# A change to a kernel

A Trainium2 kernel in raw Bass. Each change is traced through the code before it is run; then its result is given, and at the end why.

## The inputs

The reference program's inputs, by name, type and shape:

~~~text
x: float32 [16, 256, 320]
ctx_2048: float32 [16, 256, 512]
fside_S_0: float32 [256]
L0_xattn_Wq: float32 [320, 320]
L0_xattn_Wk: float32 [512, 320]
L0_xattn_Wv: float32 [512, 320]
L0_xattn_Wk_ip: float32 [512, 320]
L0_xattn_Wv_ip: float32 [512, 320]
L0_xattn_Wout: float32 [320, 320]
L0_xattn_bout: float32 [320]
L1_xattn_W_q: float32 [320, 320]
L1_xattn_W_k: float32 [512, 320]
L1_xattn_W_v: float32 [512, 320]
L1_xattn_W_k_ip: float32 [512, 320]
L1_xattn_W_v_ip: float32 [512, 320]
L1_xattn_W_out: float32 [320, 320]
L1_xattn_b_out: float32 [320]
~~~

## The kernel

This version passes the check below. Parts that the changes do not touch are left out, as marked.

~~~python
from contextlib import ExitStack
import concourse.bass as bass
from concourse import mybir
F32 = mybir.dt.float32
BF16 = mybir.dt.bfloat16
ALU = mybir.AluOpType
ACT = mybir.ActivationFunctionType
AX = mybir.AxisListType
B, S, C, CD, H, D = 16, 256, 320, 512, 20, 16
T = 256
HG = 4
SLOT = 32
CC = [(0, 107), (107, 107), (214, 106)]
MT = [(0, 128), (128, 128), (256, 64)]
KC = CD // 128
Q_PARTS = (0, 0, 0, 1, 1, 2)
K_PARTS = (0, 1, 2, 0, 1, 0)
KQ = 16 * len(Q_PARTS)
NATK = KQ
TRK = KQ + 4
LEAD = 11
SCALE = float(D) ** -0.5
EPS = 1e-12
class Plan:
    ENGINES = ("sync", "gpsimd", "scalar", "vector", "tensor")
    def __init__(self, per):
        self.ops = {e: [] for e in self.ENGINES}
        self.count, self.at, self.seen = {}, {}, {e: {} for e in self.ENGINES}
        self.period, self.per = -1, per
        self.starts = {}
    def start(self, period):
        self.period = period
        self.starts[period] = dict(self.count)
    def op(self, eng, fn, need=(), done=None, step=1):
        waits = []
        for label in need:
            if label is None:
                continue
            if label not in self.at:
                idx = label[1][0] if isinstance(label[1], tuple) else label[1]
                assert idx < 0, label
                continue
            kind, value = self.at[label]
            if self.seen[eng].get(kind, 0) < value:
                self.seen[eng][kind] = value
                waits.append((kind, value))
        if done is not None:
            kind, idx = done
            self.count[kind] = self.count.get(kind, 0) + step
            self.at[done] = (kind, self.count[kind])
            self.at[(kind.rstrip("01"), idx)] = (kind, self.count[kind])
            done = kind
        self.ops[eng].append((self.period, tuple(waits), fn, done, step))
    def same(self, p, q, grow):
        for e in self.ENGINES:
            a = [o for o in self.ops[e] if o[0] == p]
            b = [o for o in self.ops[e] if o[0] == q]
            if len(a) != len(b):
                return False
            for x, y in zip(a, b):
                if x[3] != y[3] or [w[0] for w in x[1]] != [w[0] for w in y[1]]:
                    return False
                if any(v + (q - p) * grow.get(k, 0) != w for (k, v), (_, w) in zip(x[1], y[1])):
                    return False
        return True
    def emit(self, nc, ctx):
        last = max(self.starts)
        first = None
        for f in range(1, last):
            grow = {k: self.starts[f + 1].get(k, 0) - self.starts[f].get(k, 0) for k in self.count}
            ends = [p for p in range(f + 1, last) if all(self.same(f, q, grow) for q in range(f + 1, p + 1))]
            if ends:
                first, end = f, ends[-1]
                break
        assert first is not None and end - first >= 4, (first, last)
        sems = {k: ctx.enter_context(nc.semaphore("s_" + k)) for k in self.count}
        block = ctx.enter_context(nc.Block())
        def run(eng, period, i):
            for p, waits, fn, done, step in self.ops[eng[0]]:
                if p != period:
                    continue
                for k, v in waits:
                    eng[1].wait_ge(sems[k], v if i is None else v + i * grow[k])
                ins = fn(eng[1], (lambda b: b) if i is None else (lambda b: b + i * self.per))
                if done is not None:
                    ins.then_inc(sems[done], step)
        def program(name, e):
            for p in range(-1, first):
                run((name, e), p, None)
            if any(o[0] == first for o in self.ops[name]):
                with e.Fori(0, end - first + 1) as i:
                    run((name, e), first, i)
            for p in range(end + 1, last + 2):
                run((name, e), p, None)
        @block.sync
        def _(e):
            program("sync", e)
            for k, v in self.count.items():
                if k.startswith("store"):
                    e.wait_ge(sems[k], v)
        @block.gpsimd
        def _(e):
            program("gpsimd", e)
        @block.scalar
        def _(e):
            program("scalar", e)
        @block.vector
        def _(e):
            program("vector", e)
        @block.tensor
        def _(e):
            program("tensor", e)
def xattn_layer(nc, ctx, first_layer, x_nat, x_t, ctx_t, mask, wq, wk, wv, wki, wvi, wout, bias,
                ident_h, sel_h, kmask_h, vmask_h, parts_h, y_nat, y_t):
    NT = 77 if first_layer else T - 4
    NI = T - NT
    L0 = first_layer
    def sb(name, shape, dt=F32):
        return ctx.enter_context(nc.sbuf_tensor(name + ("_0" if L0 else "_1"), shape, dt))
    def bank(name):
        return ctx.enter_context(nc.psum_tensor(name + ("_0" if L0 else "_1"), [128, 512], F32))
    WQ = sb("WQ", [128, 3, C])
    WO = sb("WO", [128, 3, C])
    WK, WKI, WV, WVI = (sb(n, [128, KC, C]) for n in ("WK", "WKI", "WV", "WVI"))
    BIAS = sb("BIAS", [128, C])
    IDENT = sb("IDENT", [128, 128])
    MASK = sb("MASK", [128, 2])
    XT = sb("XT", [128, 2, 3, S])
    CT = sb("CT", [128, 2, KC, T])
    XN = sb("XN", [128, 2, 2, C])
    QKF = sb("QKF", [128, 3, 2 * S])
    RES = sb("RES", [128, 2 * S])
    PARTS = sb("PARTS", [128, 3, 3, 2 * S], BF16)
    QS = sb("QS", [TRK, 2, H, S], BF16)
    KS = sb("KS", [TRK, 2, H, T], BF16)
    MX = sb("MX", [128, 2, 2, 8])
    NH = sb("NH", [8, 2, 2, S], BF16)
    NP = 8
    P = sb("P", [128, NP, 2 * S])
    PVS = sb("PVS", [128, 2 * S])
    ON = sb("ON", [128, 2, 2, 2, H * SLOT])
    HS = sb("HS", [128, 2, C])
    HT = sb("HT", [128, 3, S])
    Y = sb("Y", [128, 2, C])
    XB = sb("XB", [128, 2, C])
    R1 = sb("R1", [128, 2, 2, H])
    VB = sb("VB", [128, 2, 2, H, SLOT])
    if L0:
        VA = sb("VA", [NT, 2, H, SLOT])
        CZ = sb("CZ", [128, KC, 128])
        IPONE = sb("IPONE", [128, H])
        G0 = sb("G0", [NT, T])
        TPM = sb("TPM", [128, 4, 2])
        TP = sb("TP", [128, 2, NT])
        TPN = sb("TPN", [128, 2, NT])
        TPT = sb("TPT", [NT, S])
        SN = sb("SN", [128, 2, 2, NI])
        ST = sb("ST", [128, 2, 2 * S])
        TMP = sb("TMP", [128, 2, 2, NI])
        TA = sb("TA", [128, 2, 2 * S])
        YT = sb("YT", [128, 3, S])
    else:
        GL = sb("GL", [128, 2, 3, 128])
        E21 = sb("E21", [128, SLOT])
        ONES = sb("ONES", [128, 128])
        ZP = sb("ZP", [128, NP, 2 * S])
        SQ = sb("SQ", [128, KC, 4])
        CIP = sb("CIP", [128, KC, 80])
        RN = sb("RN", [128, 3, 4])
        RNI = sb("RNI", [128, 2, 4])
        KMASK = sb("KMASK", [128, 8, 4])
        KBD = sb("KBD", [128, 3, 8, 4])
        VMASK = sb("VMASK", [80, C])
        VIP = sb("VIP", [80, 2, C])
        SC = sb("SC", [128, 2, 2, 80])
        HALF = sb("HALF", [128, 2, H])
        NRM = sb("NRM", [128, 4, 2, H])
        FU = sb("FU", [128, 6, 2, 80])
        FM = sb("FM", [128, 4, 2, H])
        PT = sb("PT", [80, S])
    NAT = [bank(f"NAT{k}") for k in range(2)]
    TR = [bank(f"TR{k}") for k in range(2)]
    PV = bank("PV")
    n_misc = 3 if L0 else 2
    MISC = [bank(f"MISC{k}") for k in range(n_misc)]
    if not L0:
        GP = bank("GP")
    pl = Plan(2)
    op = pl.op
    qk_bank = {}
    misc_state = {"n": 0, "last": [None] * n_misc}
    def misc():
        k = misc_state["n"] % n_misc
        misc_state["n"] += 1
        return k, misc_state["last"][k]
    def free_after(k, label):
        misc_state["last"][k] = label
    def setup():
        n_w = 0
        def load(dst, src):
            op("sync", lambda e, bx: e.dma_start(dst, src), done=("w", 0), step=16)
        for c, (c0, cn) in enumerate(CC):
            load(WQ[0:cn, c, :], wq[c0:c0 + cn, :])
            load(WO[0:cn, c, :], wout[c0:c0 + cn, :])
        for w_sb, w_dr in ((WK, wk), (WKI, wki), (WV, wv), (WVI, wvi)):
            load(w_sb[:, :, :], w_dr.rearrange("(k p) n -> p k n", p=128))
        load(BIAS[:, :], bias)
        load(IDENT[:, :], ident_h)
        load(MASK[:, :], mask)
        for par in range(2):
            load(KS[KQ:TRK, par, :, :], sel_h)
        if not L0:
            load(KMASK[:, :, :], kmask_h)
            load(VMASK[:, :], vmask_h)
        ms = lambda ap, v: op("vector", lambda e, bx: e.memset(ap, v), done=("init", 0))
        ms(QS[KQ:TRK, :, :, :], 0.0)
        ms(VB[:, :, :, :, :], 0.0)
        if L0:
            ms(VA[:, :, :, :], 0.0)
            op("vector", lambda e, bx: e.memset(VA[:, :, :, D:D + 1], 1.0), need=[("init", 0)], done=("init", 0))
            ms(G0[:, :], 0.0)
            ms(CZ[:, :, :], 0.0)
            load(IPONE[:, :], vmask_h)
            op("vector", lambda e, bx: e.tensor_copy(VB[:, :, 0, :, D], IPONE[:, :].unsqueeze(1).broadcast_to([128, 2, H])),
               need=[("w", 0), ("init", 0)], done=("init", 0))
            op("vector", lambda e, bx: e.memset(VB[:, :, 1, :, D:D + 1], 1.0), need=[("init", 0)], done=("init", 0))
        else:
            ms(KS[0:KQ, :, :, NT:T], 0.0)
            ms(GL[:, :, :, :], 0.0)
            ms(E21[:, :], 0.0)
            ms(ONES[:, :], 1.0)
            ms(HALF[:, :, :], 0.5)
            ms(KBD[:, :, :, :], 0.0)
            op("vector", lambda e, bx: e.memset(E21[:, 21:22], 1.0), need=[("init", 0)], done=("init", 0))
            op("vector", lambda e, bx: e.memset(VB[:, :, 0, :, D:D + 1], 1.0), done=("init", 0))
            op("vector", lambda e, bx: e.memset(VB[0:NT - 128, :, 1, :, D:D + 1], 1.0), done=("init", 0))
        op("tensor", lambda e, bx: e.transpose(MISC[0][:, 0:128], IDENT[:, :], IDENT[:, :]),
           need=[("w", 0), ("init", 0)], done=("warm", 0))
    READY = [("w", 0), ("init", 0)]
    def loads(b):
        p = b % 2
        for c, (c0, cn) in enumerate(CC):
            op("sync", lambda e, bx, c=c, c0=c0, cn=cn: e.dma_start(XT[0:cn, p, c, :], x_t[bx(b), c0:c0 + cn, :]),
               need=[("qk", (b - 2, 2))], done=(f"ld{p}", b), step=16)
        op("sync", lambda e, bx: e.dma_start(CT[:, p, :, :], ctx_t[bx(b)].rearrange("(k q) t -> q k t", q=128)),
           need=[("ctlast", b - 2), ("ctpool", b - 2)], done=(f"ld{p}", b), step=16)
    def load_residual(b):
        p = b % 2
        op("sync", lambda e, bx: e.dma_start(XN[:, p, :, :], x_nat[bx(b)].rearrange("(a q) c -> q a c", q=128)),
           need=[("xb", b - 2)], done=(f"xn{p}", b), step=16)
    def group(out, pairs, need, done=None):
        for n, (lhs, rhs) in enumerate(pairs):
            op("tensor", lambda e, bx, n=n, lhs=lhs, rhs=rhs: e.matmul(
                out, lhs, rhs, start=(n == 0), stop=(n == len(pairs) - 1)),
               need=need if n == 0 else (), done=done if n == len(pairs) - 1 else None)
    def project_q(b, m):
        p, (m0, mn) = b % 2, MT[m]
        qk_bank[m], last = misc()
        group(MISC[qk_bank[m]][0:mn, 0:S], [(WQ[0:cn, c, m0:m0 + mn], XT[0:cn, p, c, :]) for c, (_, cn) in enumerate(CC)],
              READY + [("ld", b), last])
        free_after(qk_bank[m], ("qkh", (b, m)))
    def project_k(b, m):
        p, (m0, mn), k = b % 2, MT[m], qk_bank[m]
        group(MISC[k][0:mn, S:S + NT], [(WK[:, c, m0:m0 + mn], CT[:, p, c, 0:NT]) for c in range(KC)], ())
        group(MISC[k][0:mn, S + NT:S + T], [(WKI[:, c, m0:m0 + mn], CT[:, p, c, NT:T]) for c in range(KC)], (),
              ("qk", (b, m)))
        op("scalar", lambda e, bx: e.copy(QKF[0:mn, m, :], MISC[k][0:mn, :]),
           need=[("qk", (b, m)), ("parts", (b - 1, m)), ("qkfread", b - 1)], done=("qkf", (b, m)))
        op("scalar", lambda e, bx: e.copy(PARTS[0:mn, m, 0, :], MISC[k][0:mn, :]),
           need=[("spill", b - 1)], done=("qkh", (b, m)))
        op("gpsimd", lambda e, bx: e.tensor_tensor(RES[0:mn, :], QKF[0:mn, m, :], PARTS[0:mn, m, 0, :], ALU.subtract),
           need=[("qkh", (b, m)), ("parts", (b, m - 1) if m else (b - 1, 2))], done=("split", (b, m)))
    def split_rest(b, m):
        mn = MT[m][1]
        op("scalar", lambda e, bx: e.copy(PARTS[0:mn, m, 1, :], RES[0:mn, :]), need=[("split", (b, m))], done=("split2", (b, m)))
        op("gpsimd", lambda e, bx: e.tensor_tensor(PARTS[0:mn, m, 2, :], RES[0:mn, :], PARTS[0:mn, m, 1, :], ALU.subtract),
           need=[("split2", (b, m))], done=("parts", (b, m)))
    def spill_parts(b):
        p = b % 2
        for m, (m0, mn) in enumerate(MT):
            for qk in range(2):
                op("sync", lambda e, bx, m=m, m0=m0, mn=mn, qk=qk: e.dma_start(
                    parts_h[p, qk, :, m0:m0 + mn, :].rearrange("j r t -> r j t"),
                    PARTS[0:mn, m, :, qk * S:(qk + 1) * S]),
                   need=[("parts", (b, m)), ("stack", b - 2)], done=("spill", b), step=16)
    def stack_parts(b):
        p = b % 2
        for r in range(len(Q_PARTS)):
            for qk, dst, parts, n in ((0, QS, Q_PARTS, S), (1, KS, K_PARTS, T if L0 else NT)):
                op("sync", lambda e, bx, r=r, qk=qk, dst=dst, parts=parts, n=n: e.dma_start(
                    dst[16 * r:16 * r + 16, p, :, 0:n],
                    parts_h[p, qk, parts[r], :, 0:n].rearrange("(h d) t -> d h t", d=D)),
                   need=[("spill", b), ("trans", 20 * (b - 2) + 19)] + READY, done=(f"stack{p}", b), step=16)
    def project_v(b, which):
        p = b % 2
        k, last = misc()
        tag = ("vmm", (b, which))
        need = READY + [("ld", b), last] + ([("cz", b)] if L0 else [])
# ... lines 299 to 310 left out
        src = MISC[k][0:n, 0:C].rearrange("p (h d) -> p h d", d=D)
# ... lines 312 to 316 left out
    def clear_text(b):
        op("gpsimd", lambda e, bx: e.tensor_copy(CZ[:, :, NT:128], CT[:, b % 2, :, NT:128]),
           need=READY + [("ld", b), ("ctlast", b - 1)], done=("cz", b))
        pl.at[("ctpool", b)] = pl.at[("cz", b)]
# ... lines 321 to 342 left out
    def gram_text_ip(b):
        k, last = misc()
        group(MISC[k][0:NT, 0:NI], [(CT[:, b % 2, c, 0:NT], CT[:, b % 2, c, NT:T]) for c in range(KC)],
              READY + [("ld", b), last], ("g0", b))
        op("scalar", lambda e, bx: e.mul(G0[:, NT:T], MISC[k][0:NT, 0:NI], 0.5),
           need=[("g0", b), ("stmm", b - 1)] + READY, done=("g0s", b))
        free_after(k, ("g0s", b))
    def probs_t(b):
        k, last = misc()
        for a in range(2):
            op("tensor", lambda e, bx, a=a: e.transpose(MISC[k][0:NT, a * 128:(a + 1) * 128], TPN[:, a, :], IDENT[:, :]),
               need=[("tpn", b), last], done=("tpt", b))
        op("scalar", lambda e, bx: e.copy(TPT[:, :], MISC[k][0:NT, 0:S]), need=[("tpt", b), ("stmm", b - 1)], done=("tpts", b))
        free_after(k, ("tpts", b))
    def sem_natural(b):
        k, last = misc()
        for a in range(2):
            group(MISC[k][:, a * NI:(a + 1) * NI], [(TPT[:, a * 128:(a + 1) * 128], G0[:, NT:T])],
                  [("tpts", b), ("g0s", b), last], ("snmm", b))
        op("scalar", lambda e, bx: e.copy(SN[:, b % 2, :, :], MISC[k][:, 0:2 * NI].rearrange("p (a t) -> p a t", a=2)),
           need=[("snmm", b), ("max", 20 * (b - 2) + 19)], done=("sn", b))
        free_after(k, ("sn", b))
    def sem_transposed(b):
        k, last = misc()
        for a in range(2):
            group(MISC[k][:, a * S:(a + 1) * S], [(G0[:, a * 128:(a + 1) * 128], TPT[:, :])], [last], ("stmm", b))
        op("scalar", lambda e, bx: e.copy(ST[:, b % 2, :], MISC[k][:, :]),
           need=[("stmm", b), ("sadd", 20 * (b - 2) + 19)], done=("st", b))
        free_after(k, ("st", b))
    def gram(b, which):
        p = b % 2
        k, last = misc()
        need = READY + [("ld", b), last]
        if which == 0:
            group(MISC[k][:, 0:128], [(CT[:, p, c, 0:128], CT[:, p, c, 0:128]) for c in range(KC)], need)
            group(MISC[k][:, 128:132], [(CT[:, p, c, 0:128], CT[:, p, c, NT:T]) for c in range(KC)], (), ("gr", (b, 0)))
            jobs = [(GL[:, p, 0, :], MISC[k][:, 0:128], 1.0)]
            n, c0, tt = 128, 128, 0
        else:
            n, c0, tt = NT - 128, NT, 1
            group(MISC[k][0:n, 0:T], [(CT[:, p, c, 128:NT], CT[:, p, c, :]) for c in range(KC)], need, ("gr", (b, 1)))
            jobs = [(GL[0:n, p, 1, :], MISC[k][0:n, 0:128], 2.0), (GL[0:n, p, 2, 0:n], MISC[k][0:n, 128:NT], 1.0)]
        for dst, src, f in jobs:
            op("scalar", lambda e, bx, dst=dst, src=src, f=f: e.mul(dst, src, f),
               need=[("gr", (b, which)), ("gpmm", 20 * (b - 2) + 19)] + READY, done=("gl", b))
        op("scalar", lambda e, bx: e.copy(VB[0:n, p, tt, :, D + 1:D + 5],
                                          MISC[k][0:n, c0:c0 + 4].unsqueeze(1).broadcast_to([n, H, 4])),
           need=[("pv", (b - 2, 4))], done=("gl", b))
        pl.at[("gl", (b, which))] = pl.at[("gl", b)]
        free_after(k, ("gl", (b, which)))
    def ip_copies(b):
        p = b % 2
        ipc = CT[:, p, :, NT:T]
        op("gpsimd", lambda e, bx: e.tensor_tensor(SQ[:, :, :], ipc, ipc, ALU.mult),
           need=READY + [("ld", b), ("rnmm", b - 1)], done=("cip", b))
        op("gpsimd", lambda e, bx: e.tensor_copy(CIP[:, :, :].rearrange("p k (h n) -> p k h n", n=4),
                                                 ipc.unsqueeze(2).broadcast_to([128, KC, H, 4])),
           need=[("vipmm", b - 1)], done=("cip", b))
        pl.at[("ctpool", b)] = pl.at[("cip", b)]
    def ip_values(b):
        k, last = misc()
        group(MISC[k][0:80, 0:C], [(CIP[:, c, :], WVI[:, c, :]) for c in range(KC)], [("cip", b), last], ("vipmm", b))
        op("vector", lambda e, bx: e.tensor_tensor(VIP[:, b % 2, :], MISC[k][0:80, 0:C], VMASK[:, :], ALU.mult),
           need=READY + [("vipmm", b), ("ipmm", (b - 2, 1))], done=("vip", b))
        free_after(k, ("vip", b))
    def ip_norms(b):
        k, last = misc()
        group(MISC[k][:, 0:4], [(ONES[:, :], SQ[:, c, :]) for c in range(KC)], [("cip", b), last], ("rnmm", b))
        op("vector", lambda e, bx: e.tensor_copy(RN[:, 0, :], MISC[k][:, 0:4]), need=[("rnmm", b), ("rn", (b - 1, 1))], done=("rn", (b, 0)))
        free_after(k, ("rn", (b, 0)))
        op("gpsimd", lambda e, bx: e.tensor_tensor(RN[:, 1, :], RN[:, 0, :], HALF[:, 0, 0:4], ALU.pow),
           need=READY + [("rn", (b, 0)), ("rn", (b - 1, 2))], done=("rn1", b))
        op("vector", lambda e, bx: e.tensor_scalar(RN[:, 2, :], RN[:, 1, :], EPS, None, ALU.max),
           need=[("rn1", b), ("rn", (b - 1, 2))], done=("rn", (b, 1)))
        op("vector", lambda e, bx: e.reciprocal(RNI[:, b % 2, :], RN[:, 2, :]), need=[("rn", (b, 1)), ("fu", (b - 2, 0))], done=("rn", (b, 2)))
    def ip_scores(b):
        op("vector", lambda e, bx: e.tensor_tensor(
            KBD[:, 0:2, :, :], KMASK[:, :, :].unsqueeze(1).broadcast_to([128, 2, 8, 4]),
            QKF[:, 0:2, S + NT:S + T].unsqueeze(2).broadcast_to([128, 2, 8, 4]), ALU.mult),
           need=READY + [("qkf", (b, 2)), ("scmm", b - 1)], done=("kbd", b))
        op("vector", lambda e, bx: e.tensor_tensor(
            KBD[0:64, 2, :, :], KMASK[0:64, :, :], QKF[0:64, 2, S + NT:S + T].unsqueeze(1).broadcast_to([64, 8, 4]),
            ALU.mult), done=("kbd", b))
        k, last = misc()
        for a in range(2):
            for m, (_, mn) in enumerate(MT):
                w = mn // 4
                group(MISC[k][:, a * 80 + m * 32:a * 80 + m * 32 + w],
                      [(QKF[0:mn, m, a * 128:(a + 1) * 128], KBD[0:mn, m, 0:w // 4, :])],
                      [("kbd", b), last], ("scmm", b))
        pl.at[("qkfread", b)] = pl.at[("scmm", b)]
        op("vector", lambda e, bx: e.tensor_scalar(SC[:, b % 2, :, :], MISC[k][:, 0:160].rearrange("p (a n) -> p a n", a=2),
                                                   SCALE, None, ALU.mult),
           need=[("scmm", b), ("fu", (b - 2, 1))], done=("sc", b))
        free_after(k, ("sc", b))
    def maxima(s):
        b, h = divmod(s, H)
        p, k, gp, j = b % 2, s % 2, (s // HG) % 2, h % HG
        for a in range(2):
            op("tensor", lambda e, bx, a=a: e.matmul(
                NAT[k][:, a * T:(a + 1) * T], QS[0:NATK, p, h, a * 128:(a + 1) * 128], KS[0:NATK, p, h, :],
                start=True, stop=True),
               need=READY + [("stack", b), ("max", s - 2)], done=("nat", s))
        v = NAT[k][:, :].rearrange("p (a t) -> p a t", a=2)
        if L0:
            op("vector", lambda e, bx: e.tensor_tensor(TMP[:, k, :, :], v[:, :, NT:T], SN[:, p, :, :], ALU.add),
               need=[("nat", s), ("sn", b), ("max", s - 2)], done=("nadd", s))
        op("vector", lambda e, bx: e.tensor_reduce(MX[:, gp, :, j], v[:, :, 0:NT], AX.X, ALU.max, negate=True),
           need=[("nat", s), ("mxt", s // HG - 2)], done=None if L0 else ("max", s))
        if L0:
            op("vector", lambda e, bx: e.tensor_reduce(MX[:, gp, :, HG + j], TMP[:, k, :, :], AX.X, ALU.max, negate=True),
               need=[("nadd", s)], done=("max", s))
    def max_rows(g):
        b, hg = divmod(g, H // HG)
        gp, p = g % 2, b % 2
        w = 8 if L0 else 4
        k, last = misc()
        for a in range(2):
            op("tensor", lambda e, bx, a=a: e.transpose(MISC[k][0:w, a * 128:(a + 1) * 128], MX[:, gp, a, 0:w], IDENT[:, :]),
               need=[("max", HG * g + HG - 1), last], done=("mxt", g))
        op("vector", lambda e, bx: e.tensor_copy(NH[0:w, gp, 0, :], MISC[k][0:w, 0:S]),
           need=[("mxt", g), ("mrow", g - 2)], done=("nh", g))
        op("vector", lambda e, bx: e.tensor_tensor(NH[0:w, gp, 1, :], MISC[k][0:w, 0:S], NH[0:w, gp, 0, :], ALU.subtract),
           need=[("nh", g)], done=("nm", g))
        free_after(k, ("nm", g))
        for part in range(2):
            for grp in range(w // HG):
                r = KQ + 2 * part + grp
                op("sync", lambda e, bx, part=part, grp=grp, r=r: e.dma_start(
                    QS[r:r + 1, p, HG * hg:HG * hg + HG, :], NH[HG * grp:HG * grp + HG, gp, part, :]),
                   need=READY + [("nm", g), ("trans", HG * (g - 10) + 3)], done=(f"mrow{gp}", g), step=16)
    def exponentials(s):
        b, h = divmod(s, H)
        p, k = b % 2, s % 2
        for a in range(2):
            op("tensor", lambda e, bx, a=a: e.matmul(
                TR[k][:, a * S:(a + 1) * S], KS[0:TRK, p, h, a * 128:(a + 1) * 128], QS[0:TRK, p, h, :],
                start=True, stop=True),
               need=READY + [("stack", b), ("mrow", s // HG), ("sadd" if L0 else "exp", s - 2)], done=("trans", s))
        if L0:
            op("vector", lambda e, bx: e.tensor_tensor(TA[:, k, :], TR[k][:, :], ST[:, p, :], ALU.add),
               need=[("trans", s), ("st", b), ("exp", s - 2)], done=("sadd", s))
        op("scalar", lambda e, bx: e.activation(P[:, s % NP, :], TA[:, k, :] if L0 else TR[k][:, :], ACT.Exp, scale=SCALE),
           need=[("sadd" if L0 else "trans", s), ("pv", divmod((s - NP) // HG, H // HG))],
           done=("exp", s))
    def quadratic(s):
        b, h = divmod(s, H)
        p, r = b % 2, s % NP
        n2 = NT - 128
        p0, p1 = P[:, r, 0:S], P[0:n2, r, S:2 * S]
        group(GP[:, 0:S], [(GL[:, p, 0, :], p0), (GL[0:n2, p, 1, :], p1)], [("exp", s), ("gl", b), ("zp", s - 1)])
        group(GP[:, S:2 * S], [(GL[0:n2, p, 2, :], p1)], (), ("gpmm", s))
        op("vector", lambda e, bx: e.tensor_tensor(ZP[:, r, :], GP[:, :], P[:, r, :], ALU.mult),
           need=[("gpmm", s), ("pv", divmod((s - NP) // HG, H // HG))], done=("zp", s))
    def weighted_sums(g):
        b, hg = divmod(g, H // HG)
        p = b % 2
        lab = ("pv", (b, hg))
        need = [("exp", HG * g + HG - 1), ("v", b), ("pvs", g - 1)]
        rounds = []
        if L0:
            rounds.append([(PV[SLOT * j:SLOT * (j + 1), 0:S], VA[:, p, HG * hg + j, :], P[0:NT, (HG * g + j) % NP, 0:S], True, True)
                           for j in range(HG)])
            for tt in range(2):
                rounds.append([(PV[SLOT * j:SLOT * (j + 1), S:2 * S], VB[:, p, tt, HG * hg + j, :],
                                P[:, (HG * g + j) % NP, tt * S:(tt + 1) * S], tt == 0, tt == 1) for j in range(HG)])
        else:
            need.append(("gl", b))
            need.append(("zp", HG * g + HG - 1))
            for tt in range(2):
                rounds.append([(PV[SLOT * j:SLOT * (j + 1), 0:S], VB[:, p, tt, HG * hg + j, :],
                                P[:, (HG * g + j) % NP, tt * S:(tt + 1) * S], tt == 0, False) for j in range(HG)])
            for tt in range(2):
                rounds.append([(PV[SLOT * j:SLOT * (j + 1), 0:S], E21[:, :],
                                ZP[:, (HG * g + j) % NP, tt * S:(tt + 1) * S], False, tt == 1) for j in range(HG)])
        flat = [x for r in rounds for x in r]
        for n, (out, lhs, rhs, st, sp) in enumerate(flat):
            op("tensor", lambda e, bx, out=out, lhs=lhs, rhs=rhs, st=st, sp=sp: e.matmul(out, lhs, rhs, start=st, stop=sp),
               need=need if n == 0 else (), done=lab if n == len(flat) - 1 else None)
        w = 2 * S if L0 else S
        op("scalar", lambda e, bx: e.copy(PVS[:, 0:w], PV[:, 0:w]), need=[lab, ("ont", g - 1)], done=("pvs", g))
    def to_natural(g):
        b, hg = divmod(g, H // HG)
        k, last = misc()
        n = 4 if L0 else 2
        for a in range(n):
            op("tensor", lambda e, bx, a=a: e.transpose(MISC[k][:, a * 128:(a + 1) * 128], PVS[:, a * 128:(a + 1) * 128], IDENT[:, :]),
               need=[("pvs", g), last], done=("ont", g))
        op("scalar", lambda e, bx: e.copy(
            ON[:, b % 2, 0:n // 2, :, 128 * hg:128 * (hg + 1)],
            MISC[k][:, 0:n * 128].rearrange("p (v a n) -> p v a n", v=n // 2, a=2)),
           need=[("ont", g), ("hs", b - 2)], done=("on", g))
        free_after(k, ("on", g))
    def on_view(b, v):
        return ON[:, b % 2, v, :, :].rearrange("p a (h s) -> p a h s", s=SLOT)
    def residual(b):
        op("gpsimd", lambda e, bx: e.tensor_tensor(XB[:, :, :], XN[:, b % 2, :, :],
                                                   BIAS[:, :].unsqueeze(1).broadcast_to([128, 2, C]), ALU.add),
           need=READY + [("xn", b), ("y", (b - 1, 1))], done=("xb", b))
    HSV = HS[:, :, :].rearrange("p a (h d) -> p a h d", d=D)
    def combine_l0(b):
        A_, B_ = on_view(b, 0), on_view(b, 1)
        g = 5 * b + 4
        op("vector", lambda e, bx: e.reciprocal(R1[:, 0, :, :], A_[:, :, :, D]), need=[("on", g), ("hs", b - 1)], done=("cmb", (b, 0)))
        op("vector", lambda e, bx: e.reciprocal(R1[:, 1, :, :], B_[:, :, :, D]), done=("cmb", (b, 1)))
        for a in range(2):
            op("vector", lambda e, bx, a=a: e.tensor_scalar(R1[:, 1, a, :], R1[:, 1, a, :], MASK[:, a:a + 1], None, ALU.mult),
               need=READY + [("cmb", (b, 1))], done=("cmb", (b, 2)))
        bc = lambda v: R1[:, v, :, :].unsqueeze(3).broadcast_to([128, 2, H, D])
        for v, X in enumerate((A_, B_)):
            op("vector", lambda e, bx, v=v, X=X: e.tensor_tensor(X[:, :, :, 0:D], X[:, :, :, 0:D], bc(v), ALU.mult),
               need=[("cmb", (b, 2))], done=("cmb", (b, 3)))
        op("vector", lambda e, bx: e.tensor_tensor(HSV, A_[:, :, :, 0:D], B_[:, :, :, 0:D], ALU.add),
           need=[("cmb", (b, 3)), ("hst", (b - 1, 1))], done=("hs", b))
    def combine_l1(b, stage):
        A_ = on_view(b, 0)
        g = 5 * b + 4
        V = lambda fn, need=(), done=None: op("vector", fn, need=need, done=done) if stage == now[0] else None
        q = b % 2
        now = [0]
        rz = R1[:, 0, :, :]
        V(lambda e, bx: e.reciprocal(rz, A_[:, :, :, D]), [("on", g), ("hs", b - 1), ("fu", (b - 1, 0))], ("cmb", (b, 0)))
        V(lambda e, bx: e.tensor_scalar(NRM[:, 0, :, :], A_[:, :, :, D + 5], 0.0, None, ALU.max), [("nrm", b - 1)], ("cmb", (b, 1)))
        if stage == 0:
          op("gpsimd", lambda e, bx: e.tensor_tensor(NRM[:, 1, :, :], NRM[:, 0, :, :], HALF[:, :, :], ALU.pow),
           need=READY + [("cmb", (b, 1)), ("cmb", (b - 1, 2))], done=("nrm", b))
        now[0] = 1
        V(lambda e, bx: e.tensor_tensor(NRM[:, 2, :, :], NRM[:, 1, :, :], rz, ALU.mult), [("nrm", b), ("cmb", (b - 1, 3))], ("cmb", (b, 2)))
        V(lambda e, bx: e.tensor_scalar(NRM[:, 2, :, :], NRM[:, 2, :, :], EPS, None, ALU.max), [("cmb", (b, 2))], ("cmb", (b, 3)))
        V(lambda e, bx: e.reciprocal(NRM[:, 3, :, :], NRM[:, 2, :, :]), [("cmb", (b, 3)), ("cmb", (b - 1, 5))], ("cmb", (b, 4)))
        V(lambda e, bx: e.scalar_tensor_tensor(NRM[:, 3, :, :], NRM[:, 3, :, :], 0.5, rz, ALU.mult, ALU.mult), [("cmb", (b, 4))], ("cmb", (b, 5)))
        F = lambda i: FU[:, i, :, :].rearrange("p a (h n) -> p a h n", n=4)
        V(lambda e, bx: e.tensor_tensor(F(0), A_[:, :, :, D + 1:D + 5], NRM[:, 3, :, :].unsqueeze(3).broadcast_to([128, 2, H, 4]), ALU.mult),
          [("cmb", (b, 5)), ("fu", (b - 1, 0))], ("f1", b))
        V(lambda e, bx: e.tensor_tensor(FU[:, 1, :, :].rearrange("p a (h n) -> p (a h) n", n=4),
                                        FU[:, 0, :, :].rearrange("p a (h n) -> p (a h) n", n=4),
                                        RNI[:, q, :].unsqueeze(1).broadcast_to([128, 2 * H, 4]), ALU.mult),
          [("f1", b), ("rn", (b, 2)), ("fu", (b - 1, 1))], ("fu", (b, 0)))
        V(lambda e, bx: e.tensor_tensor(FU[:, 2, :, :], FU[:, 1, :, :], SC[:, q, :, :], ALU.add), [("fu", (b, 0)), ("sc", b), ("fu", (b - 1, 2))], ("fu", (b, 1)))
        V(lambda e, bx: e.tensor_reduce(FM[:, 0, :, :], F(2), AX.X, ALU.max), [("fu", (b, 1)), ("fu", (b - 1, 2))], ("f2", b))
        V(lambda e, bx: e.tensor_tensor(F(3), F(2), FM[:, 0, :, :].unsqueeze(3).broadcast_to([128, 2, H, 4]), ALU.subtract),
          [("f2", b), ("fexp", b - 1)], ("fu", (b, 2)))
        if stage == 1:
          op("scalar", lambda e, bx: e.activation(FU[:, 4, :, :], FU[:, 3, :, :], ACT.Exp), need=[("fu", (b, 2)), ("fu", (b - 1, 4))], done=("fexp", b))
        now[0] = 2
        V(lambda e, bx: e.tensor_reduce(FM[:, 1, :, :], F(4), AX.X, ALU.add), [("fexp", b), ("fu", (b - 1, 3))], ("f3", b))
        V(lambda e, bx: e.reciprocal(FM[:, 2, :, :], FM[:, 1, :, :]), [("f3", b), ("fu", (b - 1, 3))], ("f4", b))
        for a in range(2):
            V(lambda e, bx, a=a: e.tensor_scalar(FM[:, 3, a, :], FM[:, 2, a, :], MASK[:, a:a + 1], None, ALU.mult),
              READY + [("f4", b), ("fu", (b - 1, 4))], ("fu", (b, 3)))
        V(lambda e, bx: e.tensor_tensor(F(5), F(4), FM[:, 3, :, :].unsqueeze(3).broadcast_to([128, 2, H, 4]), ALU.mult),
          [("fu", (b, 3)), ("ptt", b - 1)], ("fu", (b, 4)))
        V(lambda e, bx: e.tensor_tensor(HSV, A_[:, :, :, 0:D], rz.unsqueeze(3).broadcast_to([128, 2, H, D]), ALU.mult),
          [("hst", (b - 1, 1))], ("tx", b))
    def ip_probs_t(b):
        k, last = misc()
        for a in range(2):
            op("tensor", lambda e, bx, a=a: e.transpose(MISC[k][0:80, a * 128:(a + 1) * 128], FU[:, 5, a, :], IDENT[:, :]),
               need=[("fu", (b, 4)), last], done=("ptt", b))
        op("scalar", lambda e, bx: e.copy(PT[:, :], MISC[k][0:80, 0:S]), need=[("ptt", b), ("ipmm", (b - 1, 1))], done=("pt", b))
        free_after(k, ("pt", b))
    def ip_out(b, a):
        k, last = misc()
        group(MISC[k][:, 0:C], [(PT[:, a * 128:(a + 1) * 128], VIP[:, b % 2, :])], [("pt", b), ("vip", b), last], ("ipmm", (b, a)))
        op("vector", lambda e, bx: e.tensor_tensor(HS[:, a, :], HS[:, a, :], MISC[k][:, 0:C], ALU.add),
           need=[("ipmm", (b, a)), ("tx", b)], done=("hs", b))
        pl.at[("hsa", (b, a))] = pl.at[("hs", b)]
        free_after(k, ("hsa", (b, a)))
    def hs_t(b, a):
        k, last = misc()
        for c, (c0, cn) in enumerate(CC):
            op("tensor", lambda e, bx, c=c, c0=c0, cn=cn: e.transpose(MISC[k][0:cn, c * 128:(c + 1) * 128], HS[:, a, c0:c0 + cn], IDENT[:, :]),
               need=[("hs", b), last], done=("hst", (b, a)))
        src = MISC[k][0:106, 0:384].rearrange("p (c q) -> p c q", c=3)
        op("scalar", lambda e, bx: e.copy(HT[0:106, :, a * 128:(a + 1) * 128], src),
           need=[("hst", (b, a)), ("omm", (b - 1, 1))], done=("ht", (b, a)))
        op("scalar", lambda e, bx: e.copy(HT[96:107, 0:2, a * 128:(a + 1) * 128],
                                          MISC[k][96:107, 0:256].rearrange("p (c q) -> p c q", c=2)),
           need=[("ht", (b, a))], done=("ht2", (b, a)))
        free_after(k, ("ht2", (b, a)))
    def project_out(b, a):
        k, last = misc()
        group(MISC[k][:, 0:C], [(HT[0:cn, c, a * 128:(a + 1) * 128], WO[0:cn, c, :]) for c, (_, cn) in enumerate(CC)],
              [("ht2", (b, a)), last], ("omm", (b, a)))
        op("vector", lambda e, bx: e.tensor_tensor(Y[:, a, :], MISC[k][:, 0:C], XB[:, a, :], ALU.add),
           need=[("omm", (b, a)), ("xb", b), ("store", b - 1)] + ([("ytt", (b - 1, 1))] if L0 else []), done=("y", (b, a)))
        free_after(k, ("y", (b, a)))
        if a == 1:
            op("sync", lambda e, bx: e.dma_start(y_nat[bx(b)].rearrange("(a q) c -> q a c", q=128), Y[:, :, :]),
               need=[("y", (b, 1))], done=("store", b), step=16)
    def y_transposed(b, a):
        k, last = misc()
        for c, (c0, cn) in enumerate(CC):
# ... lines 636 to 647 left out
    def at(slot, fn, *args):
        agenda.setdefault(slot, []).append((fn, args))
    for b in range(B):
        base = H * (b - 1)
# ... lines 652 to 657 left out
        at(base + 3, stack_parts, b)
        if L0:
            at(base, clear_text, b)
            at(base + 2, text_logits, b)
# ... lines 662 to 665 left out
            at(base + 7, sem_transposed, b)
            at(base + 8, project_v, b, 1)
            at(base + 10, project_v, b, 2)
        else:
            at(base, ip_copies, b)
            at(base + 2, gram, b, 0)
            at(base + 3, gram, b, 1)
            at(base + 4, project_v, b, 0)
            at(base + 6, project_v, b, 1)
            at(base + 7, ip_norms, b)
            at(base + 8, ip_scores, b)
            at(base + 13, ip_values, b)
        base = H * b
        for s in range(base, base + H):
            at(s - LEAD, maxima, s)
            at(s, exponentials, s)
            if not L0:
                at(s + 1, quadratic, s)
        for hg in range(H // HG):
            g = b * (H // HG) + hg
            at(HG * g + HG - LEAD + 1, max_rows, g)
            at(HG * g + HG + 1, weighted_sums, g)
            at(HG * g + HG + 3, to_natural, g)
        base += H
        at(base - 4, load_residual, b)
        at(base + 2, residual, b)
        if L0:
            at(base + 5, combine_l0, b)
            at(base + 9, hs_t, b, 0)
            at(base + 11, hs_t, b, 1)
            at(base + 12, project_out, b, 0)
            at(base + 13, project_out, b, 1)
            at(base + 14, y_transposed, b, 0)
            at(base + 15, y_transposed, b, 1)
        else:
            at(base + 4, combine_l1, b, 0)
            at(base + 6, combine_l1, b, 1)
            at(base + 8, combine_l1, b, 2)
            at(base + 10, ip_probs_t, b)
            at(base + 11, ip_out, b, 0)
            at(base + 12, ip_out, b, 1)
            at(base + 13, hs_t, b, 0)
            at(base + 14, hs_t, b, 1)
            at(base + 15, project_out, b, 0)
            at(base + 16, project_out, b, 1)
    setup()
    rank = {maxima: 0, max_rows: 1, exponentials: 2, quadratic: 3, weighted_sums: 4, to_natural: 5}
    for slot in sorted(agenda):
        if slot >= 0 and slot % (2 * H) == 0:
            pl.start(slot // (2 * H))
        for fn, args in sorted(agenda[slot], key=lambda x: rank.get(x[0], 6)):
            fn(*args)
    pl.emit(nc, ctx)
def build(nc, a, out):
    x1 = nc.dram_tensor("x1", (B, S, C), F32, kind="Internal").ap()
    x1_t = nc.dram_tensor("x1_t", (B, C, S), F32, kind="Internal").ap()
    parts = nc.dram_tensor("qk_parts", (2, 2, 3, C, S), BF16, kind="Internal").ap()
    with ExitStack() as ctx:
        xattn_layer(nc, ctx, True, a["x"], a["x_t"], a["ctx_t"], a["mask"],
                    a["L0_xattn_Wq"], a["L0_xattn_Wk"], a["L0_xattn_Wv"], a["L0_xattn_Wk_ip"], a["L0_xattn_Wv_ip"],
                    a["L0_xattn_Wout"], a["bias0"], a["ident"], a["sel0"], None, a["ip_rows"], parts, x1, x1_t)
    with ExitStack() as ctx:
        xattn_layer(nc, ctx, False, x1, x1_t, a["ctx_t"], a["mask"],
                    a["L1_xattn_W_q"], a["L1_xattn_W_k"], a["L1_xattn_W_v"], a["L1_xattn_W_k_ip"], a["L1_xattn_W_v_ip"],
                    a["L1_xattn_W_out"], a["bias1"], a["ident"], a["sel1"], a["kmask"], a["vmask"], parts, out, None)
def kernel(**inputs):
    import numpy as np
# ... lines 733 to 755 left out
    for name, v in arr.items():
        arrays[f"in_{name}"] = v
        args[name] = nc.dram_tensor(f"in_{name}", v.shape, mybir.dt.from_np(v.dtype), kind="ExternalInput").ap()
    out = nc.dram_tensor("out_0", (B, S, C), F32, kind="ExternalOutput").ap()
# ... lines 760 to 763 left out
~~~

## The check

Each version is built for the chip and then run in the instruction-level simulator with its race detector on. The run must end, and the outputs must be finite and agree with the reference within bounds. A version can fail by a data race, a semaphore race, a deadlock, NaN or inf, wrong values, a read of memory that it has not written, or a refusal by the build. The simulator fills memory that was never written with NaN and refuses most reads of bytes that still belong to an earlier tile.

## Change 1, to the kernel above

~~~diff
--- before.py
+++ after.py
@@ -2,6 +2,7 @@
 import concourse.bass as bass
 from concourse import mybir
 F32 = mybir.dt.float32
+F32R = mybir.dt.float32r
 BF16 = mybir.dt.bfloat16
 ALU = mybir.AluOpType
 ACT = mybir.ActivationFunctionType
@@ -138,7 +139,7 @@
     NP = 8
     P = sb("P", [128, NP, 2 * S])
     PVS = sb("PVS", [128, 2 * S])
-    ON = sb("ON", [128, 2, 2, 2, H * SLOT])
+    ON = sb("ON", [128, 2, 2 if L0 else 1, 2, H * SLOT])
     HS = sb("HS", [128, 2, C])
     HT = sb("HT", [128, 3, S])
     Y = sb("Y", [128, 2, C])
@@ -160,10 +161,15 @@
         TA = sb("TA", [128, 2, 2 * S])
         YT = sb("YT", [128, 3, S])
     else:
-        GL = sb("GL", [128, 2, 3, 128])
+        GH = sb("GH", [128, 2, 3, 128], F32R)
+        GL = sb("GL", [128, 2, 3, 128], F32R)
+        NS = 4
+        PH = sb("PH", [128, NS, 2 * S], F32R)
+        PL = sb("PL", [128, NS, 2 * S], F32R)
         E21 = sb("E21", [128, SLOT])
         ONES = sb("ONES", [128, 128])
-        ZP = sb("ZP", [128, NP, 2 * S])
+        ZP = sb("ZP", [128, 2, 2 * S])
+        ZS = sb("ZS", [128, NP, S])
         SQ = sb("SQ", [128, KC, 4])
         CIP = sb("CIP", [128, KC, 80])
         RN = sb("RN", [128, 3, 4])
@@ -226,7 +232,8 @@
             op("vector", lambda e, bx: e.memset(VB[:, :, 1, :, D:D + 1], 1.0), need=[("init", 0)], done=("init", 0))
         else:
             ms(KS[0:KQ, :, :, NT:T], 0.0)
-            ms(GL[:, :, :, :], 0.0)
+            ms(GH[:, :, :, :].bitcast(F32), 0.0)
+            ms(GL[:, :, :, :].bitcast(F32), 0.0)
             ms(E21[:, :], 0.0)
             ms(ONES[:, :], 1.0)
             ms(HALF[:, :, :], 0.5)
@@ -376,18 +383,22 @@
         if which == 0:
             group(MISC[k][:, 0:128], [(CT[:, p, c, 0:128], CT[:, p, c, 0:128]) for c in range(KC)], need)
             group(MISC[k][:, 128:132], [(CT[:, p, c, 0:128], CT[:, p, c, NT:T]) for c in range(KC)], (), ("gr", (b, 0)))
-            jobs = [(GL[:, p, 0, :], MISC[k][:, 0:128], 1.0)]
+            jobs = [(GH[:, p, 0, :], GL[:, p, 0, :], MISC[k][:, 0:128], 1.0)]
             n, c0, tt = 128, 128, 0
         else:
             n, c0, tt = NT - 128, NT, 1
             group(MISC[k][0:n, 0:T], [(CT[:, p, c, 128:NT], CT[:, p, c, :]) for c in range(KC)], need, ("gr", (b, 1)))
-            jobs = [(GL[0:n, p, 1, :], MISC[k][0:n, 0:128], 2.0), (GL[0:n, p, 2, 0:n], MISC[k][0:n, 128:NT], 1.0)]
-        for dst, src, f in jobs:
-            op("scalar", lambda e, bx, dst=dst, src=src, f=f: e.mul(dst, src, f),
-               need=[("gr", (b, which)), ("gpmm", 20 * (b - 2) + 19)] + READY, done=("gl", b))
+            jobs = [(GH[0:n, p, 1, :], GL[0:n, p, 1, :], MISC[k][0:n, 0:128], 2.0),
+                    (GH[0:n, p, 2, 0:n], GL[0:n, p, 2, 0:n], MISC[k][0:n, 128:NT], 1.0)]
         op("scalar", lambda e, bx: e.copy(VB[0:n, p, tt, :, D + 1:D + 5],
                                           MISC[k][0:n, c0:c0 + 4].unsqueeze(1).broadcast_to([n, H, 4])),
-           need=[("pv", (b - 2, 4))], done=("gl", b))
+           need=[("gr", (b, which)), ("pv", (b - 2, 4))] + READY, done=("vc", b))
+        for hi, lo, src, f in jobs:
+            op("scalar", lambda e, bx, hi=hi, src=src, f=f: e.mul(hi, src, f),
+               need=[("gpmm", 20 * (b - 2) + 19)], done=("gh", b))
+        for hi, lo, src, f in jobs:
+            op("vector", lambda e, bx, hi=hi, lo=lo, src=src, f=f: e.scalar_tensor_tensor(
+                lo, src, f, hi.bitcast(F32), ALU.mult, ALU.subtract), need=[("gh", b)], done=("gl", b))
         pl.at[("gl", (b, which))] = pl.at[("gl", b)]
         free_after(k, ("gl", (b, which)))
     def ip_copies(b):
@@ -444,14 +455,14 @@
                 start=True, stop=True),
                need=READY + [("stack", b), ("max", s - 2)], done=("nat", s))
         v = NAT[k][:, :].rearrange("p (a t) -> p a t", a=2)
+        op("vector", lambda e, bx: e.tensor_reduce(MX[:, gp, :, j], v[:, :, 0:NT], AX.X, ALU.max),
+           need=[("nat", s), ("mxt", s // HG - 2)] + ([("sn", b), ("max", s - 2)] if L0 else []),
+           done=None if L0 else ("max", s))
         if L0:
-            op("vector", lambda e, bx: e.tensor_tensor(TMP[:, k, :, :], v[:, :, NT:T], SN[:, p, :, :], ALU.add),
-               need=[("nat", s), ("sn", b), ("max", s - 2)], done=("nadd", s))
-        op("vector", lambda e, bx: e.tensor_reduce(MX[:, gp, :, j], v[:, :, 0:NT], AX.X, ALU.max, negate=True),
-           need=[("nat", s), ("mxt", s // HG - 2)], done=None if L0 else ("max", s))
-        if L0:
-            op("vector", lambda e, bx: e.tensor_reduce(MX[:, gp, :, HG + j], TMP[:, k, :, :], AX.X, ALU.max, negate=True),
-               need=[("nadd", s)], done=("max", s))
+            for a in range(2):
+                op("vector", lambda e, bx, a=a: e.tensor_tensor_reduce(
+                    TMP[:, k, a, :], v[:, a, NT:T], SN[:, p, a, :], 1.0, -3.0e38, ALU.add, ALU.max,
+                    MX[:, gp, a, HG + j:HG + j + 1]), done=("max", s))
     def max_rows(g):
         b, hg = divmod(g, H // HG)
         gp, p = g % 2, b % 2
@@ -460,9 +471,10 @@
         for a in range(2):
             op("tensor", lambda e, bx, a=a: e.transpose(MISC[k][0:w, a * 128:(a + 1) * 128], MX[:, gp, a, 0:w], IDENT[:, :]),
                need=[("max", HG * g + HG - 1), last], done=("mxt", g))
-        op("vector", lambda e, bx: e.tensor_copy(NH[0:w, gp, 0, :], MISC[k][0:w, 0:S]),
+        op("scalar", lambda e, bx: e.mul(NH[0:w, gp, 0, :], MISC[k][0:w, 0:S], -1.0),
            need=[("mxt", g), ("mrow", g - 2)], done=("nh", g))
-        op("vector", lambda e, bx: e.tensor_tensor(NH[0:w, gp, 1, :], MISC[k][0:w, 0:S], NH[0:w, gp, 0, :], ALU.subtract),
+        op("vector", lambda e, bx: e.scalar_tensor_tensor(NH[0:w, gp, 1, :], MISC[k][0:w, 0:S], -1.0, NH[0:w, gp, 0, :],
+                                                              ALU.mult, ALU.subtract),
            need=[("nh", g)], done=("nm", g))
         free_after(k, ("nm", g))
         for part in range(2):
@@ -485,15 +497,22 @@
         op("scalar", lambda e, bx: e.activation(P[:, s % NP, :], TA[:, k, :] if L0 else TR[k][:, :], ACT.Exp, scale=SCALE),
            need=[("sadd" if L0 else "trans", s), ("pv", divmod((s - NP) // HG, H // HG))],
            done=("exp", s))
+    def split_exponentials(s):
+        r, k = s % NP, s % NS
+        op("scalar", lambda e, bx: e.copy(PH[:, k, :], P[:, r, :]), need=[("exp", s), ("gpmm", s - NS)], done=("ph", s))
+        op("gpsimd", lambda e, bx: e.tensor_tensor(PL[:, k, :], P[:, r, :], PH[:, k, :].bitcast(F32), ALU.subtract),
+           need=[("ph", s)], done=("pl", s))
     def quadratic(s):
         b, h = divmod(s, H)
-        p, r = b % 2, s % NP
+        p, r, k = b % 2, s % NP, s % NS
         n2 = NT - 128
-        p0, p1 = P[:, r, 0:S], P[0:n2, r, S:2 * S]
-        group(GP[:, 0:S], [(GL[:, p, 0, :], p0), (GL[0:n2, p, 1, :], p1)], [("exp", s), ("gl", b), ("zp", s - 1)])
-        group(GP[:, S:2 * S], [(GL[0:n2, p, 2, :], p1)], (), ("gpmm", s))
-        op("vector", lambda e, bx: e.tensor_tensor(ZP[:, r, :], GP[:, :], P[:, r, :], ALU.mult),
-           need=[("gpmm", s), ("pv", divmod((s - NP) // HG, H // HG))], done=("zp", s))
+        three = lambda n, g, c0: [(X[0:n, p, g, :], Z[0:n, k, c0:c0 + S]) for X, Z in ((GH, PH), (GL, PH), (GH, PL))]
+        group(GP[:, 0:S], three(128, 0, 0) + three(n2, 1, S), [("pl", s), ("gl", b), ("zp", s - 1)])
+        group(GP[:, S:2 * S], three(n2, 2, S), (), ("gpmm", s))
+        op("vector", lambda e, bx: e.tensor_tensor(ZP[:, s % 2, :], GP[:, :], P[:, r, :], ALU.mult),
+           need=[("gpmm", s), ("zs", s - 2)], done=("zp", s))
+        op("gpsimd", lambda e, bx: e.tensor_tensor(ZS[:, r, :], ZP[:, s % 2, 0:S], ZP[:, s % 2, S:2 * S], ALU.add),
+           need=[("zp", s), ("pv", divmod((s - NP) // HG, H // HG))], done=("zs", s))
     def weighted_sums(g):
         b, hg = divmod(g, H // HG)
         p = b % 2
@@ -507,14 +526,13 @@
                 rounds.append([(PV[SLOT * j:SLOT * (j + 1), S:2 * S], VB[:, p, tt, HG * hg + j, :],
                                 P[:, (HG * g + j) % NP, tt * S:(tt + 1) * S], tt == 0, tt == 1) for j in range(HG)])
         else:
-            need.append(("gl", b))
-            need.append(("zp", HG * g + HG - 1))
+            need.append(("vc", b))
+            need.append(("zs", HG * g + HG - 1))
             for tt in range(2):
                 rounds.append([(PV[SLOT * j:SLOT * (j + 1), 0:S], VB[:, p, tt, HG * hg + j, :],
                                 P[:, (HG * g + j) % NP, tt * S:(tt + 1) * S], tt == 0, False) for j in range(HG)])
-            for tt in range(2):
-                rounds.append([(PV[SLOT * j:SLOT * (j + 1), 0:S], E21[:, :],
-                                ZP[:, (HG * g + j) % NP, tt * S:(tt + 1) * S], False, tt == 1) for j in range(HG)])
+            rounds.append([(PV[SLOT * j:SLOT * (j + 1), 0:S], E21[:, :], ZS[:, (HG * g + j) % NP, :], False, True)
+                           for j in range(HG)])
         flat = [x for r in rounds for x in r]
         for n, (out, lhs, rhs, st, sp) in enumerate(flat):
             op("tensor", lambda e, bx, out=out, lhs=lhs, rhs=rhs, st=st, sp=sp: e.matmul(out, lhs, rhs, start=st, stop=sp),
@@ -550,9 +568,9 @@
                need=READY + [("cmb", (b, 1))], done=("cmb", (b, 2)))
         bc = lambda v: R1[:, v, :, :].unsqueeze(3).broadcast_to([128, 2, H, D])
         for v, X in enumerate((A_, B_)):
-            op("vector", lambda e, bx, v=v, X=X: e.tensor_tensor(X[:, :, :, 0:D], X[:, :, :, 0:D], bc(v), ALU.mult),
+            op("gpsimd", lambda e, bx, v=v, X=X: e.tensor_tensor(X[:, :, :, 0:D], X[:, :, :, 0:D], bc(v), ALU.mult),
                need=[("cmb", (b, 2))], done=("cmb", (b, 3)))
-        op("vector", lambda e, bx: e.tensor_tensor(HSV, A_[:, :, :, 0:D], B_[:, :, :, 0:D], ALU.add),
+        op("gpsimd", lambda e, bx: e.tensor_tensor(HSV, A_[:, :, :, 0:D], B_[:, :, :, 0:D], ALU.add),
            need=[("cmb", (b, 3)), ("hst", (b - 1, 1))], done=("hs", b))
     def combine_l1(b, stage):
         A_ = on_view(b, 0)
@@ -672,20 +690,21 @@
             at(base + 3, gram, b, 1)
             at(base + 4, project_v, b, 0)
             at(base + 6, project_v, b, 1)
-            at(base + 7, ip_norms, b)
-            at(base + 8, ip_scores, b)
-            at(base + 13, ip_values, b)
+            at(base + 8, ip_norms, b)
+            at(base + 9, ip_scores, b)
+            at(base + 14, ip_values, b)
         base = H * b
         for s in range(base, base + H):
             at(s - LEAD, maxima, s)
             at(s, exponentials, s)
             if not L0:
-                at(s + 1, quadratic, s)
+                at(s, split_exponentials, s)
+                at(s + 2, quadratic, s)
         for hg in range(H // HG):
             g = b * (H // HG) + hg
             at(HG * g + HG - LEAD + 1, max_rows, g)
-            at(HG * g + HG + 1, weighted_sums, g)
-            at(HG * g + HG + 3, to_natural, g)
+            at(HG * g + HG + (1 if L0 else 2), weighted_sums, g)
+            at(HG * g + HG + (3 if L0 else 4), to_natural, g)
         base += H
         at(base - 4, load_residual, b)
         at(base + 2, residual, b)
@@ -698,23 +717,24 @@
             at(base + 14, y_transposed, b, 0)
             at(base + 15, y_transposed, b, 1)
         else:
-            at(base + 4, combine_l1, b, 0)
-            at(base + 6, combine_l1, b, 1)
-            at(base + 8, combine_l1, b, 2)
-            at(base + 10, ip_probs_t, b)
-            at(base + 11, ip_out, b, 0)
-            at(base + 12, ip_out, b, 1)
-            at(base + 13, hs_t, b, 0)
-            at(base + 14, hs_t, b, 1)
-            at(base + 15, project_out, b, 0)
-            at(base + 16, project_out, b, 1)
+            at(base + 5, combine_l1, b, 0)
+            at(base + 7, combine_l1, b, 1)
+            at(base + 9, combine_l1, b, 2)
+            at(base + 11, ip_probs_t, b)
+            at(base + 12, ip_out, b, 0)
+            at(base + 13, ip_out, b, 1)
+            at(base + 14, hs_t, b, 0)
+            at(base + 15, hs_t, b, 1)
+            at(base + 16, project_out, b, 0)
+            at(base + 17, project_out, b, 1)
     setup()
-    rank = {maxima: 0, max_rows: 1, exponentials: 2, quadratic: 3, weighted_sums: 4, to_natural: 5}
+    rank = {maxima: 0, max_rows: 1, exponentials: 2, split_exponentials: 2, quadratic: 3, weighted_sums: 4, to_natural: 5}
     for slot in sorted(agenda):
         if slot >= 0 and slot % (2 * H) == 0:
             pl.start(slot // (2 * H))
         for fn, args in sorted(agenda[slot], key=lambda x: rank.get(x[0], 6)):
             fn(*args)
+    assert misc_state["n"] // B * 2 % n_misc == 0 and 2 * H % NP == 0
     pl.emit(nc, ctx)
 def build(nc, a, out):
     x1 = nc.dram_tensor("x1", (B, S, C), F32, kind="Internal").ap()
~~~

### Trace

1. The hunks in order.
- `F32R` is added. `ON` has one value plane in L1.
- New L1 tiles are `GH`, `PH`, `PL` (float32r) and `ZS`; `GL` becomes float32r. `ZP` shrinks to 2 slots.
- `GH` and `GL` are zeroed through `bitcast(F32)`.
- `gram`: the `VB` copy comes first ("vc", scalar), then the hi muls ("gh", scalar), then the lo parts ("gl", vector).
- `maxima`: the sign flips. In L0 two `tensor_tensor_reduce` replace the add and the reduce.
- `max_rows`: scalar writes `NH` part 0, vector part 1.
- `split_exponentials` is new. `quadratic` uses three products, and gpsimd sums the halves into `ZS`. `weighted_sums` reads `ZS`.
- `combine_l0`: three ops move to gpsimd.
- L1 slots shift, and an assert on the misc count is added.

2. Space in L1, bytes per partition. Weights and constants `WQ`..`MASK`: 29960. `XT` 6144, `CT` 8192, `XN` 5120, `QKF` 6144, `RES` 2048, `PARTS` 9216 give 66824. `QS` and `KS` give 107784. `MX`, `NH`, `P`, `PVS` give 128392. `ON` 10240, `HS`, `HT`, `Y`, `XB`, `R1`, `VB` give 159944. The L1 tiles are 6144 (`GH`, `GL`) + 16384 (`PH`, `PL`) + 4096 (`ZP`) + 8192 (`ZS`) + 14000 for the rest = 48816. The total is 208760. The Trainium skill's SBUF page gives about 208 KiB usable, so about 4,000 bytes remain, enough for small alignment padding.

3. `ON` with one plane: L1 writes `0:n // 2` with n=2, so plane 0, and reads only `on_view(b, 0)`. In bounds.

4. `gram`: can the bank be reused while "vc" still reads it? `free_after` names only "gl". The vector op waits on "gh", incremented by scalar muls that follow the vc copy on scalar. The skill's PSUM page calls the ScalarE queue strict FIFO, so the copy is finished when the mul is. Scalar and vector do not read the bank together, since the lo op waits for the latest "gh". For which=1 both muls precede both lo ops.

5. Did the waits survive? The vc copy waits "gr", pv(b-2,4) and READY; the following muls on scalar inherit "gr" and READY and add gpmm 20(b-2)+19. For b=3, gram runs at slot 42. quadratic(39) is emitted at 41, and weighted_sums(9) at 4·9+6=42 with rank 4 before rank 6, so both labels exist. `GL` has no gpmm wait of its own, but "gh" carries it. Rows 0:124 and columns 124:128 of plane 2 come from the zero memset, so the 128-column stationary read is written.

6. L0 maxima: `tensor_reduce` now waits "nat", "mxt", "sn" and max s-2, and both following ops inherit these on vector. They depend on none of its output. "max" rises by 2 per head, the label keeps the second value, and PE and `max_rows` wait for that. Each has one PSUM input (`v`) and one SBUF input (`SN`). The accumulator column HG+j is written for j=0..3 before the w=8 transpose. The skill does not say how the builder types this instruction's arguments; that stays open.

7. Signs: MX=max, NH0=bf16(-max), NH1=-max-NH0, the same pair as before. Scalar waits mrow g-2 before writing part 0. Vector waits nh g, which carries it to part 1. The sync DMAs wait nm g, which follows both.

8. `split_exponentials`, slots: s=0..3 use k=0..3, with negative labels skipped. s=4 waits gpmm 0, emitted in slot 2. s=39 uses k=3 and waits gpmm 35. `PH` readers of s-4 are PE and gpsimd; gpmm s-4 waited pl s-4, so both are done. The gpsimd write of `PL` waits ph s, which follows that same gpmm wait. Scalar waits exp s before reading `P`, as the same-engine dependence needs.

9. `quadratic`: PE waits pl s, gl b and zp s-1. GP's first half is finished before the second group's start clears the bank bits; nothing accumulates afterwards. Vector waits gpmm and zs s-2, so slot s%2 of `ZP` is free. gpsimd waits zp s and, for s=8, pv of group 0 (slot 6) before rewriting `ZS` slot 0. gpsimd touches no PSUM. Rows 124:128 of the second half are 0 times `P`, so they add zero to `ZS`.

10. `weighted_sums(g)` at slot 4g+6 waits zs 4g+3, emitted at slot 4g+5. That chain covers zp, gpmm and pl, so exp s+8, waiting pv, cannot overwrite `P` early. The last round has stop True and E21 column 21, one sum replacing two.

11. `combine_l0`: "cmb" now has two incrementing engines. With base c, vector reaches c+4; gpsimd waits c+4, adds to c+6, waits c+6, then raises "hs". Vector's next reciprocal waits hs b-1. No increments overlap a wait, so this suspicion dissolves. `R1` and `ON` are protected by that same "hs"; `HS` by the hst wait on gpsimd itself.

12. L1 shifts. `ip_norms(b)` at 20(b-1)+8 needs fu(b-2,0), emitted at 20(b-1)+7. `ip_scores` at +9 needs fu(b-2,1), also +7. `ip_values` at +14 needs ipmm(b-2,1), at +13. combine at 20(b+1)+5 needs on(5b+4), emitted at +4. residual(b) at 20(b+1)+2 needs y(b-1,1) at 20b+17. Every wait names an earlier op in one linear order, so no cycle forms.

13. Assert: L1 has n_misc 2, so 2·n is even; 40 % 8 = 0. L0 counts 3+3+1+1+1+1+5+5+2+2+2=26 plus `text_logits`, whose lines are left out; one call gives 27, and 54 % 3 = 0. Loop folding: periods 1..6 likely emit the same waits, so end-first can be 5.

14. float32r: both matmul operands are float32r, produced by scalar, vector and gpsimd writes with that output type. hi·hi + lo·hi + hi·lo drops only lo·lo, so precision should hold. The zero memset through a float32 view is the sole producer not typed float32r; the skill does not say whether a check objects.

15. Weighing: no race, missing label or unwritten read emerges. The riskiest new access is the `PL`/`PH` slot reuse, closed by `("gpmm", s - NS)` behind `("pl", s)`. Residual risk is a build refusal over float32r or `tensor_tensor_reduce`. The forecast is a pass.

Verdict before the run: it passes the check (chance of passing: 76 in 100).

### Result

The version passed the check.

## Why change 1 passed

A near version failed with a data race:

~~~text
RaceCondition: Single-core race (core 0)
WRITE(ZP_1) without proper synchronization with prior op READ(ZP_1) which is Pool instruction #392, but this WRITE is only synchronized with Pool instructions through #388.
Prior Instruction I-6655 :  PL TensorTensor wait:S[s_zp]>=R[Pool_tmp_6628] out=[dt.float32@ZS_1_set+1280:[[2048, 128], [1, 256]]] in=[dt.float32@ZP_1_set+1024:[[1536, 128], [1, 256]], dt.float32@ZP_1_set+1280:[[1536, 128], [1, 256]]] op=AluOpType.add  update:S[s_zs]++1
[cut]
~~~

From that version to this one:

~~~diff
--- before.py
+++ after.py
@@ -164,10 +164,10 @@
         GH = sb("GH", [128, 2, 3, 128], F32R)
         GL = sb("GL", [128, 2, 3, 128], F32R)
-        NS = 3
+        NS = 4
         PH = sb("PH", [128, NS, 2 * S], F32R)
         PL = sb("PL", [128, NS, 2 * S], F32R)
         E21 = sb("E21", [128, SLOT])
         ONES = sb("ONES", [128, 128])
-        ZP = sb("ZP", [128, NS, 2 * S])
+        ZP = sb("ZP", [128, 2, 2 * S])
         ZS = sb("ZS", [128, NP, S])
         SQ = sb("SQ", [128, KC, 4])
@@ -510,7 +510,7 @@
         group(GP[:, 0:S], three(128, 0, 0) + three(n2, 1, S), [("pl", s), ("gl", b), ("zp", s - 1)])
         group(GP[:, S:2 * S], three(n2, 2, S), (), ("gpmm", s))
-        op("vector", lambda e, bx: e.tensor_tensor(ZP[:, k, :], GP[:, :], P[:, r, :], ALU.mult),
-           need=[("gpmm", s), ("zs", s - NS)], done=("zp", s))
-        op("gpsimd", lambda e, bx: e.tensor_tensor(ZS[:, r, :], ZP[:, k, 0:S], ZP[:, k, S:2 * S], ALU.add),
+        op("vector", lambda e, bx: e.tensor_tensor(ZP[:, s % 2, :], GP[:, :], P[:, r, :], ALU.mult),
+           need=[("gpmm", s), ("zs", s - 2)], done=("zp", s))
+        op("gpsimd", lambda e, bx: e.tensor_tensor(ZS[:, r, :], ZP[:, s % 2, 0:S], ZP[:, s % 2, S:2 * S], ALU.add),
            need=[("zp", s), ("pv", divmod((s - NP) // HG, H // HG))], done=("zs", s))
     def weighted_sums(g):
@@ -735,4 +735,5 @@
         for fn, args in sorted(agenda[slot], key=lambda x: rank.get(x[0], 6)):
             fn(*args)
+    assert misc_state["n"] // B * 2 % n_misc == 0 and 2 * H % NP == 0
     pl.emit(nc, ctx)
 def build(nc, a, out):
~~~

The riskiest place is the loop folding. `emit` replays period `first` under `Fori`. Wait values move by `grow[k]` and DRAM indices by `bx`, but slot numbers such as `s % 2` stay as traced. `same` compares semaphores and wait values, never slots. A ring indexed by head therefore needs a size that divides the 2·20 = 40 heads of a period. Here 40 % 4 = 0 for `PH`/`PL`, 40 % 2 = 0 for `ZP` and 40 % 8 = 0 for `P`/`ZS`.

The near version had `NS = 3`, and 40 % 3 = 1. `quadratic(s)` sits at slot s+2, so period 1 holds heads 38 to 77, with ring slots 38 % 3 = 2 and 77 % 3 = 2. On the next trip head 78 writes slot 2 again, while `("zs", s - NS)` covers only head 75; head 77's read is unordered.

The message fits: a Pool add reads `ZP_1_set+1024` with row 1536, slot 2 of three, and the write is synchronized only through #388, not #392. The exact heads are likely, since the message does not name them. The rule comes from the code; the message shows the missing order. `NS = 4` and `s % 2` with `("zs", s - 2)` keep slot and wait aligned over the back edge.

The trace in hindsight. The closest step is 13, which looks at folding and computes "40 % 8 = 0" but never tests 40 against `NS` = 4 or the two `ZP` slots. Steps 8 and 9 check slot reuse in straight trace order only, and step 15 calls the reuse "closed by `("gpmm", s - NS)`"; that wait alone does not hold over the back edge, it also needs 40 % 4 = 0. The 208760 bytes, the roughly 4,000 left, the misc count of 26 plus one and the fold of 5 all recount. The pass settles, for this check, the doubts on the float32r memset view and on `tensor_tensor_reduce`. Step 13 rested on the left-out `text_logits`, and said so.

To carry over. When a change adds or resizes a ring of slots in a kernel that replays one traced period in a hardware loop, check that the ring size divides the uses per period, since a wait on `s - NS` protects the right slot over the back edge only then.
